# A change to a kernel

A Trainium2 kernel in Tile. Each change is traced through the code before it is run; then its result is given, and at the end why.

## The inputs

From the reference program:

~~~python
kernel_name = 'mk_gnn_ffn_d1_gnn_r8_7d8d88'
~~~

The reference program's inputs, by name, type and shape:

~~~text
x: float32 [1250, 512]
src: int32 [40000]
dst: int32 [40000]
L0_gnn_W1: float32 [512, 16]
L0_gnn_b1: float32 [16]
L0_gnn_W2: float32 [16, 512]
L0_gnn_b2: float32 [512]
L0_ffn_Wr: float32 [512, 8]
L0_ffn_br: float32 [8]
L0_ffn_W1: float32 [8, 512, 256]
L0_ffn_b1: float32 [8, 256]
L0_ffn_W2: float32 [8, 256, 512]
L0_ffn_b2: float32 [8, 512]
~~~

## The kernel

This version passes the check below.

~~~python
from contextlib import ExitStack
import concourse.bass as bass
import concourse.tile as tile
from concourse import mybir
from concourse.masks import make_identity
from concourse._compat import with_exitstack
F32 = mybir.dt.float32
F32R = mybir.dt.float32r
BF16 = mybir.dt.bfloat16
F16 = mybir.dt.float16
I32 = mybir.dt.int32
AF = mybir.ActivationFunctionType
ALU = mybir.AluOpType
AX = mybir.AxisListType
PSUM = bass.MemoryType.PSUM
DRAM = bass.MemoryType.DRAM
P = 125
NT = 10
N = P * NT
NCH = 320
BLOCKS = [(0, 128, 8), (128, 128, 12), (256, 64, 4)]
SPANS = [(0, 64, 6, 8), (64, 128, 8, 6), (128, 256, 12, 4), (256, 320, 4, 8)]
G = 16
ROFF = [0, 8, 20]
NREL = 24
PADL = 6
BW = 636
D = 512
KD = D // 128
F = 16
NE = 8
H = 256
EPS = 1e-5
LNC = [(0, 500), (500, 1000), (1000, 1250)]
C_R, C_W, C_M = F, F + NE, F + NE + F + 1
NA = C_M + 1
NS = 17
NS0 = 14
KZ = 66
NX = NA - C_R
NW = D + NX
@with_exitstack
def gnn_ffn_kernel(
    ctx: ExitStack,
    tc: tile.TileContext,
    x: bass.AP,
    xT: bass.AP,
    src: bass.AP,
    dst: bass.AP,
    g_w1: bass.AP,
    g_b1: bass.AP,
    g_w2: bass.AP,
    g_b2: bass.AP,
    f_wr: bass.AP,
    f_br: bass.AP,
    f_w1: bass.AP,
    f_b1: bass.AP,
    f_w2: bass.AP,
    f_b2: bass.AP,
    out: bass.AP,
):
    nc = tc.nc
    V = nc.vector
    A = nc.scalar
    MM = nc.tensor.matmul
    ctx.enter_context(tc.manual_schedule())
    ctx.enter_context(nc.allow_low_precision(reason="whole numbers, exact in their types"))
    const = ctx.enter_context(tc.tile_pool(name="const", bufs=1))
    dram = ctx.enter_context(tc.tile_pool(name="dram", bufs=1, space=DRAM))
    res = ctx.enter_context(tc.tile_pool(name="res", bufs=1))
    ps = ctx.enter_context(tc.tile_pool(name="ps", bufs=1, space=PSUM))
    build = ExitStack()
    wtile = const.tile([128, 512], BF16, name="wtile")
    V.memset(wtile, 0.0)
    act0 = const.tile([128, 1], F32, name="act0")
    V.memset(act0, 1.0)
    A.activation(act0, act0, AF.Sqrt)
    def keep_warm(dest, n):
        for _ in range(n):
            MM(dest, wtile[:, :128], wtile[:, :dest.shape[1]], start=True, stop=True)
    pwarm = ps.tile([128, 512], F32, name="pwarm", tag="A", bufs=3)
    keep_warm(pwarm, 11)
    idx = {}
    for name, a in (("src", src), ("dst", dst)):
        idx[name] = const.tile([128, 3, P], I32, name=f"idx_{name}")
        nc.sync.dma_start(idx[name][:, 0:2, :],
                          a[64 * P:].rearrange("(b q p) -> q b p", b=2, p=P))
        nc.sync.dma_start(idx[name][:, 2, :], a[:128 * P].rearrange("(q p) -> q p", p=P))
    wa = const.tile([128, KD, NA], F32, name="wa")
    w17 = res.tile([F + 1, D], F32, name="w17", tag="junk")
    nc.sync.dma_start(w17[:F], g_w2)
    nc.sync.dma_start(w17[F:], g_b2[None, :])
    nc.sync.dma_start(wa[:, :, :F], g_w1.rearrange("(k p) f -> p k f", p=128))
    nc.sync.dma_start(wa[:, :, C_R:C_W], f_wr.rearrange("(k p) e -> p k e", p=128))
    xs = res.tile([P, NT, D], F32, name="xs")
    xTs = res.tile([128, KD, N], F32, name="xTs", tag="xw")
    for name, T in (("T", 0), ("x", 0), ("T", 1), ("x", 1), ("x", 2), ("T", 2), ("x", 3), ("x", 4)):
        if name == "x":
            nc.sync.dma_start(xs[:, 2 * T:2 * T + 2, :],
                              x[250 * T:250 * T + 250].rearrange("(p j) d -> p j d", j=2))
        else:
            n0, n1 = LNC[T]
            nc.sync.dma_start(xTs[:, :, n0:n1], xT[:, :, n0:n1])
    w1 = res.tile([128, NE, KD, H], F32, name="w1")
    for e in range(NE):
        nc.sync.dma_start(w1[:, e], f_w1[e].rearrange("(k p) h -> p k h", p=128))
    ident = const.tile([128, 128], F32, name="ident")
    make_identity(nc, ident)
    identb = const.tile([128, 128], BF16, name="identb")
    A.copy(identb, ident)
    iota16 = const.tile([128, 128, G], BF16, name="iota16")
    nc.gpsimd.iota(iota16, pattern=[[1, 128], [0, G]], base=0, channel_multiplier=0,
                   allow_small_or_imprecise_dtypes=True)
    ones512 = const.tile([128, 128], F32, name="ones512")
    nc.gpsimd.memset(ones512, 1.0 / D)
    nc.gpsimd.memset(wa[:, :, C_M:], 1.0 / D)
    lim = const.tile([128, 3], F32, name="lim")
    nc.gpsimd.memset(lim[:, 1:2], 11.0)
    nc.gpsimd.memset(lim[:64, 0:1], 5.0)
    nc.gpsimd.memset(lim[64:, 0:1], 7.0)
    nc.gpsimd.memset(lim[:64, 2:3], 3.0)
    nc.gpsimd.memset(lim[64:, 2:3], 8192.0)
    one = const.tile([128, 1], F32, name="one")
    nc.gpsimd.memset(one, 1.0)
    eps = const.tile([128, 1], F32, name="eps")
    nc.gpsimd.memset(eps, EPS)
    onesb = const.tile([128, 128], BF16, name="onesb")
    nc.gpsimd.memset(onesb, 1.0)
    iota_x = const.tile([128, BW], F16, name="iota_x")
    nc.gpsimd.iota(iota_x, pattern=[[1, BW]], base=-PADL, channel_multiplier=0,
                   allow_small_or_imprecise_dtypes=True)
    iota_row = const.tile([128, 128], F32, name="iota_row")
    nc.gpsimd.iota(iota_row, pattern=[[1, 128]], base=0, channel_multiplier=0,
                   allow_small_or_imprecise_dtypes=True)
    iota_p = const.tile([128, 1], F32, name="iota_p")
    nc.gpsimd.iota(iota_p, pattern=[[0, 1]], base=0, channel_multiplier=1,
                   allow_small_or_imprecise_dtypes=True)
    iota_pi = const.tile([128, 1], I32, name="iota_pi")
    nc.gpsimd.iota(iota_pi, pattern=[[0, 1]], base=0, channel_multiplier=1)
    ta = const.tile([P, 2, NT], F32, name="ta")
    nc.gpsimd.iota(ta[:, 0].rearrange("p (T j) -> p T j", j=2), pattern=[[0, 5], [1, 2]],
                   base=1, channel_multiplier=2, allow_small_or_imprecise_dtypes=True)
    nc.gpsimd.iota(ta[:, 1].rearrange("p (T j) -> p T j", j=2), pattern=[[1, 5], [0, 2]],
                   base=0, channel_multiplier=0, allow_small_or_imprecise_dtypes=True)
    iota128 = const.tile([P, NS, NT], F32, name="iota128")
    nc.gpsimd.iota(iota128, pattern=[[128, NS], [0, NT]], base=0, channel_multiplier=0,
                   allow_small_or_imprecise_dtypes=True)
    gb1 = const.tile([P, F], F32, name="gb1")
    br = const.tile([P, NE], F32, name="br")
    wraw = const.tile([KZ, NW], F32, name="wraw")
    fbr = const.tile([3 * NE, H + D], F32, name="fbr")
    def late_loads():
        nc.sync.dma_start(gb1, g_b1[None, :].to_broadcast([P, F]))
        nc.sync.dma_start(br, f_br[None, :].to_broadcast([P, NE]))
        for i in range(4):
            nc.sync.dma_start(wraw[16 * i:16 * i + 16, :D], g_w2)
        nc.sync.dma_start(wraw[64:66, :D], g_b2[None, :].to_broadcast([2, D]))
        for i in range(3):
            nc.sync.dma_start(fbr[NE * i:NE * i + NE, :H], f_b1)
            nc.sync.dma_start(fbr[NE * i:NE * i + NE, H:], f_b2)
    def split_index(pool, i, name):
        half = pool.tile([128, 3, P], I32, name=f"half_{name}", tag=f"t0{name}")
        V.tensor_scalar(half, i, 1, None, op0=ALU.arith_shift_right)
        q = pool.tile([128, 3, P], I32, name=f"q_{name}", tag=f"t1{name}")
        V.tensor_scalar(q, half, 8389.0, None, op0=ALU.mult)
        par = pool.tile([128, 3, P], I32, name=f"par_{name}")
        V.tensor_scalar(par, i, 1, None, op0=ALU.bitwise_and)
        V.tensor_scalar(q, q, 20, None, op0=ALU.arith_shift_right)
        return half, q, par
    def index_lo(pool, half, q, name):
        lo = pool.tile([128, 3, P], BF16, name=f"lo_{name}")
        V.scalar_tensor_tensor(lo, q, -float(P), half, op0=ALU.mult, op1=ALU.add)
        return lo
    def index_hi(pool, q, par, name):
        hi = pool.tile([128, 3, P], BF16, name=f"hi_{name}")
        V.scalar_tensor_tensor(hi, q, 2.0, par, op0=ALU.mult, op1=ALU.add)
        return hi
    def by_edge(pool, v, name, dt):
        p_ = ps.tile([P, NCH], v.dtype, name=f"pe_{name}", tag="m", bufs=3)
        for b in range(3):
            m0, n, _ = BLOCKS[b]
            nc.tensor.transpose(p_[:, m0:m0 + n], v[:n, b, :],
                                (identb if v.dtype == BF16 else ident)[:n, :n])
        v_ = pool.tile([P, NCH], dt, name=f"e_{name}")
        A.copy(v_, p_)
        return v_
    def bc(v, n=F):
        return v[:, :, None].to_broadcast([P, NT, n])
    phc = res.tile([P, NT, NA], F32, name="phc")
    ss = res.tile([P, NT], F32, name="ss")
    a2 = res.tile([P, NT, F + 1], F32, name="a2")
    V.memset(a2[:, :, F:], 1.0)
    x1 = res.tile([P, 2, NT], F32, name="x1")
    r1 = res.tile([P, 2, NT], F32, name="r1")
    sc = res.tile([P, NT], F32, name="sc")
    dinv = r1[:, 0]
    dinv2 = res.tile([P, NT], F32, name="dinv2")
    b1d = res.tile([P, NT, F], F32, name="b1d")
    Cp = build.enter_context(tc.tile_pool(name="Cp", bufs=1))
    C = [Cp.tile([128, 10 * W, n], BF16, name=f"C{b}") for b, (m0, n, W) in enumerate(BLOCKS)]
    B = [Cp.tile([n, BW], BF16, name=f"B{b}") for b, (m0, n, W) in enumerate(BLOCKS)]
    cnt = [Cp.tile([n, W // 2, 2], BF16, name=f"cnt{b}") for b, (m0, n, W) in enumerate(BLOCKS)]
    wk = build.enter_context(tc.tile_pool(name="wk", bufs=1))
    flag = wk.tile([1, 1], I32, name="flag")
    edges = ExitStack()
    ed = edges.enter_context(tc.tile_pool(name="ed", bufs=1))
    half, q, par = split_index(ed, idx["src"], "f")
    lo = index_lo(ed, half, q, "f")
    e_lo = by_edge(ed, lo, "lo", BF16)
    pw = ps.tile([128, KD, F + 1], F32, name="pw", tag="m", bufs=3)
    for k in range(KD):
        nc.tensor.transpose(pw[:, k, :], w17[:, k * 128:(k + 1) * 128], ident[:F + 1, :F + 1])
    A.copy(wa[:, :, C_W:C_M], pw)
    pc = ps.tile([128, C_M], F32, name="pc", tag="m", bufs=3)
    for k in range(KD):
        MM(pc, ones512, wa[:, k, :C_M], start=(k == 0), stop=(k == KD - 1))
    keep_warm(pwarm, 4)
    dmin = ed.tile([128, 3], I32, name="dmin")
    V.tensor_reduce(dmin, idx["dst"], axis=AX.X, op=ALU.min)
    dm2 = ed.tile([128, 3], I32, name="dm2")
    V.tensor_scalar(dm2, dmin, 1, None, op0=ALU.arith_shift_right)
    nd20 = ed.tile([128, 3], F32, name="nd20")
    V.tensor_scalar(nd20, dm2, -20.0, None, op0=ALU.mult)
    hi = index_hi(ed, q, par, "f")
    rel10 = ed.tile([128, 3, P], BF16, name="rel10")
    for b in range(3):
        A.activation(rel10[:, b], idx["dst"][:, b], AF.Identity, scale=10.0, bias=nd20[:, b:b + 1])
    cb = ed.tile([128, 3, P], BF16, name="cb")
    V.tensor_add(cb, rel10, hi)
    e_cb = by_edge(ed, cb, "cb", BF16)
    V.tensor_sub(wa[:, :, :C_M], wa[:, :, :C_M], pc[:, None, :].to_broadcast([128, KD, C_M]))
    olo = [ed.tile([P, 128, G], BF16, name=f"olo{i}") for i in range(2)]
    ocb = [ed.tile([P, 120, G], BF16, name=f"ocb{i}") for i in range(2)]
    for i in range(2):
        nc.gpsimd.memset(olo[i][:, P:, :], 0.0)
    nc.gpsimd.memset(C[0][:, 60:80, 0:64], 0.0)
    late_loads()
    groups = []
    for m0, m1, W, nb in SPANS:
        b = [i for i, (a, n, _) in enumerate(BLOCKS) if a <= m0 < a + n][0]
        groups += [(g, W, nb, b) for g in range(m0, m1, G)]
    def onehots(i):
        g, W, nb, b = groups[i]
        V.tensor_tensor(olo[i % 2][:, :P, :], e_lo[:, None, g:g + G].to_broadcast([P, P, G]),
                        iota16[:P, :P, :], op=ALU.is_equal)
        V.tensor_tensor(ocb[i % 2][:, :10 * W, :],
                        e_cb[:, None, g:g + G].to_broadcast([P, 10 * W, G]),
                        iota16[:P, :10 * W, :], op=ALU.is_equal)
    def counts(i, warm=0):
        g, W, nb, b = groups[i]
        for s in range(0, G, nb):
            n = min(nb, G - s)
            pb = ps.tile([128, n, 10 * W], F32, name=f"pb{g}_{s}", tag="A", bufs=3)
            if s == 0:
                keep_warm(pb.rearrange("p c n -> p (c n)"), warm)
            for c in range(n):
                MM(pb[:, c, :], olo[i % 2][:, :, s + c], ocb[i % 2][:, :10 * W, s + c],
                   start=True, stop=True)
            mo = g + s - BLOCKS[b][0]
            A.copy(C[b][:, :10 * W, mo:mo + n], pb.rearrange("p c n -> p n c"))
    xw = wk.tile([NA, N], F32, name="xw")
    phs = {}
    nx0 = ed.tile([P, NT], F32, name="nx0")
    for t in range(0, NT, 2):
        nc.gpsimd.tensor_scalar(nx0[:, t:t + 2], xs[:, t:t + 2, 0], -1.0, None, op0=ALU.mult)
    def ln_w1(i):
        c, k = divmod(i, KD)
        n0, n1 = LNC[c]
        if k == 0:
            phs[c] = ps.tile([NA, 512], F32, name=f"ph{c}", tag="ph")
        MM(phs[c][:, :n1 - n0], wa[:, k, :], xTs[:, k, n0:n1], start=(k == 0), stop=(k == KD - 1))
        if k == KD - 1:
            A.copy(xw[:, n0:n1], phs[c][:, :n1 - n0])
    def ln_turn():
        pt = ps.tile([P, NT, NA], F32, name="pt", tag="pa")
        for t in range(NT):
            nc.tensor.transpose(pt[:, t, :], xw[:, t * P:t * P + P], ident[:NA, :NA])
        A.copy(phc, pt)
    junk = res.tile([P, D], F32, name="junk", tag="junk")
    def ln_square(t):
        A.activation(junk, xs[:, t, :], AF.Square, bias=nx0[:, t:t + 1], accum_out=ss[:, t:t + 1])
    dm2f = ed.tile([128, 3], F32, name="dm2f")
    def count_rel(b, pcnt):
        m0, n, W = BLOCKS[b]
        ohr = ed.tile([P, W, n], BF16, name=f"ohr{b}", tag=("t0f", "ohr", "t1f")[b])
        V.tensor_tensor(
            ohr[:, :W, :n].rearrange("p w (g i) -> p w g i", i=G),
            e_rel[:, m0:m0 + n].rearrange("p (g i) -> p g i", i=G)[:, None].to_broadcast(
                [P, W, n // G, G]),
            iota16[:P, 0:10 * W:10, None, :].to_broadcast([P, W, n // G, G]), op=ALU.is_equal)
        for r in range(W):
            c = ROFF[b] + r
            MM(pcnt[:n, c:c + 1], ohr[:, r, :n], onesb[:P, :1], start=True, stop=True)
        A.copy(cnt[b].rearrange("p r j -> p (r j)"), pcnt[:n, ROFF[b]:ROFF[b] + W])
        V.tensor_scalar(B[b], iota_x[:n], dm2f[:n, b:b + 1], None, op0=ALU.is_equal)
    def window_ops(t):
        for b, (m0, n, W) in enumerate(BLOCKS):
            for r in range(W // 2):
                o = PADL + P * t - r
                yield b, r, B[b][:n, o:o + 128]
    def degree(pdeg, t):
        ops = list(window_ops(t))
        for i, (b, r, lhsT) in enumerate(ops):
            MM(pdeg[:, t, :], lhsT, cnt[b][:, r, :], start=(i == 0), stop=(i == len(ops) - 1))
    h3 = [wk.tile([P, NT, 3, F], BF16, name=f"h3_{i}") for i in range(2)]
    hf = wk.tile([P, NT, F], F32, name="hf")
    rest = wk.tile([P, NT, F], F32, name="rest")
    pa = {}
    y3s = {}
    JOBS = [(0, 0, 4), (0, 4, 8), (1, 0, 4), (1, 4, 8), (1, 8, 12), (2, 0, 4)]
    def first_parts():
        yield V.tensor_mul(h3[0][:, :, 0, :], phc[:, :, :F], bc(sc))
        yield V.tensor_mul(hf, phc[:, :, :F], bc(sc))
        yield V.tensor_sub(rest, hf, h3[0][:, :, 0, :])
        yield V.tensor_copy(h3[0][:, :, 1, :], rest)
        yield V.tensor_sub(h3[0][:, :, 2, :], rest, h3[0][:, :, 1, :])
    def window_sums(layer, q):
        b, r0, r1 = JOBS[q]
        n = BLOCKS[b][1]
        py = ps.tile([128, 10, 3, F], F32, name=f"py{layer}_{q}", tag="m", bufs=3)
        for r in range(r0, r1):
            for h in range(NT):
                MM(py[:n, r - r0].rearrange("p c f -> p (c f)"), C[b][:P, r * 10 + h, :],
                   h3[layer][:, h].rearrange("p c f -> p (c f)"), start=(h == 0),
                   stop=(h == NT - 1))
        return py
    def window_parts(layer, q, py):
        b, r0, r1 = JOBS[q]
        n, nr = BLOCKS[b][1], r1 - r0
        y = wk.tile([128, 4, F], F32, name=f"y{layer}_{q}", tag="y", bufs=2)
        y3 = wk.tile([128, 4, 3, F], BF16, name=f"y3{layer}_{q}", tag="y3", bufs=3)
        V.tensor_reduce(y[:n, :nr], py[:n, :nr].rearrange("p r c f -> p r f c"), axis=AX.X,
                        op=ALU.add)
        V.tensor_copy(y3[:n, :nr, 0, :], y[:n, :nr])
        V.tensor_sub(y[:n, :nr], y[:n, :nr], y3[:n, :nr, 0, :])
        V.tensor_copy(y3[:n, :nr, 1, :], y[:n, :nr])
        V.tensor_sub(y3[:n, :nr, 2, :], y[:n, :nr], y3[:n, :nr, 1, :])
        y3s[layer, q] = y3
    def combine(layer, q):
        b, r0, r1 = JOBS[q]
        n = BLOCKS[b][1]
        if q == 0:
            pa[layer] = ps.tile([128, 5, 2, 3, F], F32, name=f"pa{layer}", tag="pa")
        for r in range(r0, r1, 2):
            for t in range(5):
                o = PADL + P * t - r // 2
                MM(pa[layer][:, t].rearrange("p j c f -> p (j c f)"), B[b][:n, o:o + 128],
                   y3s[layer, q][:n, r - r0:r - r0 + 2].rearrange("p j c f -> p (j c f)"),
                   start=(q == 0 and r == r0 and t == 0), stop=False, skip_group_check=True)
    def loops(layer):
        MM(pa[layer].rearrange("p t j c f -> p (t j c f)"), identb[:P],
           h3[layer].rearrange("p t c f -> p (t c f)"), start=False, stop=True,
           skip_group_check=True)
        V.tensor_reduce(hf, pa[layer][:P].rearrange("p t j c f -> p (t j) f c"), axis=AX.X,
                        op=ALU.add)
    dm = ed.tile([P, NT], F32, name="dm")
    wid = ed.tile([128, 3], F32, name="wid")
    dmax = ed.tile([128, 3], F32, name="dmax")
    py = {}
    for i in range(len(groups)):
        onehots(i)
        if i == 0:
            for k in range(KD):
                ln_w1(k)
        counts(i)
        if i == 2:
            e_rel = by_edge(ed, rel10, "rel", BF16)
            V.tensor_copy(dm2f, dm2)
            V.tensor_reduce(dmax, idx["dst"], axis=AX.X, op=ALU.max)
            V.scalar_tensor_tensor(wid, dm2, -2.0, dmax, op0=ALU.mult, op1=ALU.add)
            V.tensor_tensor(wid, wid, lim, op=ALU.is_gt)
            pv = ps.tile([1, 3], F32, name="pv", tag="m", bufs=3)
            MM(pv, one, wid, start=True, stop=True)
        if i == 3:
            V.tensor_reduce(flag, pv, axis=AX.X, op=ALU.max)
        if 1 <= i <= 8:
            ln_w1(i + 3)
        if 1 <= i <= NT:
            ln_square(i - 1)
        if i in (3, 4, 5):
            if i == 3:
                pcnt = ps.tile([128, NREL], F32, name="pcnt", tag="m", bufs=3)
            count_rel(i - 3, pcnt)
        if i == 9:
            ln_turn()
        if 6 <= i <= 10:
            if i == 6:
                pdeg = ps.tile([128, 5, 2], F32, name="pdeg", tag="m", bufs=3)
            degree(pdeg, i - 6)
        if i == 11:
            V.tensor_scalar(x1[:, 0], pdeg[:P].rearrange("p t j -> p (t j)"), 1.0, None,
                            op0=ALU.add)
            V.tensor_add(dm, phc[:, :, C_M], nx0)
            V.tensor_mul(dm, dm, dm)
            V.scalar_tensor_tensor(ss, dm, -float(D), ss, op0=ALU.mult, op1=ALU.add)
            V.tensor_scalar(x1[:, 1], ss, 1.0 / D, EPS, op0=ALU.mult, op1=ALU.add)
            A.activation(r1, x1, AF.Sqrt)
        if i == 12:
            V.reciprocal(r1, r1)
            V.tensor_mul(sc, r1[:, 0], r1[:, 1])
            parts = first_parts()
            for _ in range(2):
                next(parts)
        if i == 13:
            for _ in parts:
                pass
        if 14 <= i <= 18:
            py[i - 14] = window_sums(0, i - 14)
        if 15 <= i <= 19:
            window_parts(0, i - 15, py[i - 15])
        if 16 <= i:
            combine(0, i - 16)
        if i == 16:
            V.tensor_mul(dinv2, dinv, dinv)
            V.tensor_mul(b1d, gb1[:, None, :].to_broadcast([P, NT, F]), bc(dinv))
    py[5] = window_sums(0, 5)
    combine(0, 4)
    window_parts(0, 5, py[5])
    combine(0, 5)
    loops(0)
    edges.close()
    w2 = res.tile([128, NE, 2, D], F32, name="w2", tag="xw")
    for e in range(NE):
        nc.sync.dma_start(w2[:, e], f_w2[e].rearrange("(m p) o -> p m o", p=128))
    V.tensor_mul(hf, hf, bc(dinv2))
    V.tensor_add(hf, hf, b1d)
    V.tensor_scalar(h3[1][:, :, 0, :], hf, 0.0, None, op0=ALU.max)
    V.scalar_tensor_tensor(rest, hf, 0.0, h3[1][:, :, 0, :], op0=ALU.max, op1=ALU.subtract)
    V.tensor_copy(h3[1][:, :, 1, :], rest)
    V.tensor_sub(h3[1][:, :, 2, :], rest, h3[1][:, :, 1, :])
    py = {0: window_sums(1, 0)}
    for q in range(6):
        if q < 5:
            py[q + 1] = window_sums(1, q + 1)
        window_parts(1, q, py[q])
        if q:
            combine(1, q - 1)
    combine(1, 5)
    loops(1)
    V.tensor_mul(a2[:, :, :F], hf, bc(dinv))
    def general_path():
        with ExitStack() as gs:
            ga = gs.enter_context(tc.tile_pool(name="ga", bufs=1))
            gw = gs.enter_context(tc.tile_pool(name="gw", bufs=2))
            eg = {}
            for name in ("src", "dst"):
                half, q, par = split_index(ga, idx[name], f"g{name}")
                lo = index_lo(ga, half, q, f"g{name}")
                hi = index_hi(ga, q, par, f"g{name}")
                eg[name] = (by_edge(ga, lo, f"glo{name}", F32),
                            by_edge(ga, hi, f"ghi{name}", F32))
            def onehots(name, m, dt):
                lo, hi = eg[name]
                o = gw.tile([P, P], dt, name=f"o{name}{m}", tag=f"o{name}{dt}")
                V.tensor_scalar(o, iota_row[:P, :P], lo[:, m:m + 1], None, op0=ALU.is_equal)
                oh = gw.tile([P, NT], dt, name=f"oh{name}{m}", tag=f"oh{name}{dt}")
                V.tensor_scalar(oh, iota_row[:P, :NT], hi[:, m:m + 1], None, op0=ALU.is_equal)
                return o, oh
            pdeg = ps.tile([P, NT], F32, name="gpdeg", tag="ph")
            for m in range(NCH):
                o, oh = onehots("dst", m, BF16)
                MM(pdeg, o, oh, start=(m == 0), stop=(m == NCH - 1))
            gd = ga.tile([P, NT], F32, name="gd")
            V.tensor_scalar(gd, pdeg, 1.0, None, op0=ALU.add)
            A.activation(gd, gd, AF.Sqrt)
            V.reciprocal(gd, gd)
            V.tensor_mul(sc, gd, r1[:, 1])
            hs = ga.tile([P, NT, F], F32, name="ghs")
            V.tensor_mul(hs, phc[:, :, :F], bc(sc))
            h3 = ga.tile([P, NT, 3, F], BF16, name="gh3")
            rest = ga.tile([P, NT, F], F32, name="grest")
            for layer in range(2):
                V.tensor_copy(h3[:, :, 0, :], hs)
                V.tensor_sub(rest, hs, h3[:, :, 0, :])
                V.tensor_copy(h3[:, :, 1, :], rest)
                V.tensor_sub(h3[:, :, 2, :], rest, h3[:, :, 1, :])
                acc = ps.tile([P, NT, F], F32, name=f"gacc{layer}", tag="pa")
                for m in range(NCH):
                    o, oh = onehots("src", m, BF16)
                    pT = ps.tile([P, P], BF16, name=f"pT{layer}_{m}", tag="m", bufs=3)
                    nc.tensor.transpose(pT, o, identb[:P, :P])
                    oT = gw.tile([P, P], BF16, name=f"oT{layer}_{m}", tag="oT")
                    A.copy(oT, pT)
                    pg = ps.tile([P, NT, 3 * F], F32, name=f"pg{layer}_{m}", tag="A", bufs=3)
                    MM(pg.rearrange("p t f -> p (t f)"), oT, h3.rearrange("p t c f -> p (t c f)"),
                       start=True, stop=True)
                    pick = gw.tile([P, NT, 3 * F], F32, name=f"pick{layer}_{m}", tag="pick")
                    V.tensor_mul(pick, pg, bc(oh, 3 * F))
                    msg = gw.tile([P, F], F32, name=f"msg{layer}_{m}", tag="msg")
                    V.tensor_reduce(msg, pick.rearrange("p t (c f) -> p f c t", c=3), axis=AX.XY,
                                    op=ALU.add)
                    od, odh = onehots("dst", m, F32)
                    put = gw.tile([P, NT, F], F32, name=f"put{layer}_{m}", tag="put")
                    V.tensor_mul(put, bc(odh), msg[:, None, :].to_broadcast([P, NT, F]))
                    MM(acc.rearrange("p t f -> p (t f)"), od, put.rearrange("p t f -> p (t f)"),
                       start=(m == 0), stop=(m == NCH - 1))
                V.tensor_add(hs, acc, hs)
                V.tensor_mul(hs, hs, bc(gd))
                if layer == 0:
                    V.tensor_add(hs, hs, gb1[:, None, :].to_broadcast([P, NT, F]))
                    V.scalar_tensor_tensor(hs, hs, 0.0, bc(gd), op0=ALU.max, op1=ALU.mult)
            V.tensor_copy(a2[:, :, :F], hs)
    general = nc.values_load(flag[0:1, 0:1], min_val=0, max_val=1)
    with tc.If(general > 0):
        general_path()
    build.close()
    rt = ctx.enter_context(tc.tile_pool(name="rt", bufs=1))
    fp = ctx.enter_context(tc.tile_pool(name="fp", bufs=2))
    dd = dram.tile([N, D], F32, name="dd")
    MASK = -4096
    def high(dest, v):
        V.tensor_scalar(dest.bitcast(I32), v.bitcast(I32), MASK, None, op0=ALU.bitwise_and)
    pwT = ps.tile([128, KD, KZ], F32, name="pwT", tag="m", bufs=3)
    for k in range(KD):
        nc.tensor.transpose(pwT[:, k, :], wraw[:, k * 128:(k + 1) * 128], ident[:KZ, :KZ])
    wT = rt.tile([128, KD, KZ], F32, name="wT")
    A.copy(wT, pwT)
    pwr = ps.tile([KZ, NX], F32, name="pwr", tag="m", bufs=3)
    for k in range(KD):
        MM(pwr, wT[:, k, :], wa[:, k, C_R:], start=(k == 0), stop=(k == KD - 1))
    A.copy(wraw[:, D:], pwr)
    isl = rt.tile([KZ, 3], F32, name="isl")
    isi = rt.tile([KZ, 2], I32, name="isi")
    V.tensor_scalar(isi[:, 0:1], iota_pi[:KZ], 4, None, op0=ALU.arith_shift_right)
    V.tensor_scalar(isi[:, 1:2], isi[:, 0:1], 1, None, op0=ALU.bitwise_and)
    V.tensor_scalar(isl[:, 0:1], iota_p[:KZ], 65.0, None, op0=ALU.is_equal)
    V.tensor_tensor(isl[:, 1:2], isl[:, 0:1], isi[:, 1:2], op=ALU.add)
    V.tensor_scalar(isl[:, 2:3], isl[:, 1:2], -1.0, 1.0, op0=ALU.mult, op1=ALU.add)
    wh = rt.tile([KZ, NW], F32, name="wh")
    high(wh, wraw)
    wl = rt.tile([KZ, NW], F32, name="wl")
    V.tensor_sub(wl, wraw, wh)
    V.tensor_scalar(wh, wh, isl[:, 2:3], None, op0=ALU.mult)
    wst = rt.tile([KZ, NW], F32R, name="wst")
    V.scalar_tensor_tensor(wst, wl, isl[:, 1:2], wh, op0=ALU.mult, op1=ALU.add)
    fbp = rt.tile([3 * NE, 3, H + D], BF16, name="fbp")
    fbx = rt.tile([3 * NE, H + D], F32, name="fbx")
    V.tensor_copy(fbp[:, 0], fbr)
    V.tensor_sub(fbx, fbr, fbp[:, 0])
    V.tensor_copy(fbp[:, 1], fbx)
    V.tensor_sub(fbp[:, 2], fbx, fbp[:, 1])
    isb = rt.tile([3 * NE, 4], F32, name="isb")
    V.tensor_scalar(isb[:, 0:1], iota_p[:3 * NE], float(NE), None, op0=ALU.is_ge)
    V.tensor_scalar(isb[:, 1:2], iota_p[:3 * NE], float(2 * NE), None, op0=ALU.is_ge)
    V.tensor_tensor(isb[:, 2:3], isb[:, 0:1], isb[:, 1:2], op=ALU.add)
    V.scalar_tensor_tensor(isb[:, 3:4], isb[:, 2:3], -float(NE), iota_p[:3 * NE], op0=ALU.mult,
                           op1=ALU.add)
    fb3 = rt.tile([3 * NE, H + D], BF16, name="fb3")
    fsel = rt.tile([3 * NE, 3], F32, name="fsel")
    V.tensor_scalar(fsel, iota_row[:3 * NE, :3], isb[:, 2:3], None, op0=ALU.is_equal)
    V.tensor_scalar(fb3, fbp[:, 0], fsel[:, 0:1], None, op0=ALU.mult)
    for i in (1, 2):
        V.scalar_tensor_tensor(fb3, fbp[:, i], fsel[:, i:i + 1], fb3, op0=ALU.mult, op1=ALU.add)
    reset = rt.tile([P, NE, NT], BF16, name="reset")
    V.memset(reset, 1.0)
    V.memset(reset[:, :, 0:1], 0.0)
    tri = rt.tile([P, 128], BF16, name="tri")
    V.tensor_scalar(tri, iota_row[:P], iota_p[:P], -1.0, op0=ALU.is_le, op1=ALU.mult)
    ones9 = rt.tile([128, NE + 1], F32, name="ones9")
    V.memset(ones9, 1.0)
    nti = rt.tile([128, NE + 1], I32, name="nti")
    V.memset(nti, 0)
    z = rt.tile([P, NT, KZ], F32, name="z")
    V.memset(z[:, :, 64:66], 1.0)
    a2b = a2[:, :, None, :F].to_broadcast([P, NT, 2, F])
    zh = z[:, :, 0:32].rearrange("p t (i f) -> p t i f", i=2)
    V.tensor_scalar(zh.bitcast(I32), a2b.bitcast(I32), MASK, None, op0=ALU.bitwise_and)
    V.tensor_sub(z[:, :, 32:64].rearrange("p t (i f) -> p t i f", i=2), a2b, zh)
    zT = rt.tile([KZ, NT, P], F32R, name="zT")
    pax = ps.tile([P, NT, NX], F32, name="pax", tag="pa")
    for t0 in range(0, NT, 4):
        n = min(4, NT - t0)
        pz = ps.tile([KZ, 4, P], F32, name=f"pzT{t0}", tag="m", bufs=3)
        for i in range(n):
            nc.tensor.transpose(pz[:, i, :], z[:, t0 + i, :], ident[:P, :P])
        A.copy(zT[:, t0:t0 + n, :], pz[:, :n, :])
    for t in range(NT):
        MM(pax[:, t, :], zT[:, t, :], wst[:, D:], start=True, stop=True)
    for t in range(NT):
        po = ps.tile([P, D], F32, name=f"pz{t}", tag="A", bufs=3)
        MM(po, zT[:, t, :], wst[:, :D], start=True, stop=True)
        if t % 2 == 0:
            dt_ = fp.tile([P, 2, D], F32, name=f"dt{t}", tag="dt", bufs=3)
        A.copy(dt_[:, t % 2], po)
        if t % 2:
            T = t // 2
            nc.sync.dma_start(dd[250 * T:250 * T + 250].rearrange("(p j) d -> p j d", j=2), dt_)
        if t == 4:
            qf = rt.tile([P, NT, F + 1], F32, name="qf")
            V.scalar_tensor_tensor(qf, phc[:, :, C_W:C_M], 2.0, pax[:, :, NE:NE + F + 1],
                                   op0=ALU.mult, op1=ALU.add)
            lg = rt.tile([P, NT, NE], F32, name="lg")
            V.tensor_add(lg, pax[:, :, :NE], phc[:, :, C_R:C_W])
            V.tensor_mul(qf, qf, a2)
            sd = rt.tile([P, NT], F32, name="sd")
            V.tensor_reduce(sd, qf, axis=AX.X, op=ALU.add)
            V.tensor_add(sd, sd, ss)
            A.activation(sd, sd, AF.Sqrt, scale=1.0 / D, bias=eps[:P])
    bs = rt.tile([P, NT, NE], F32, name="bs")
    V.tensor_mul(bs, br[:, None, :].to_broadcast([P, NT, NE]), bc(sd, NE))
    V.tensor_add(lg, lg, bs)
    best = rt.tile([P, NT], F32, name="best")
    V.tensor_reduce(best, lg, axis=AX.X, op=ALU.max)
    key = rt.tile([P, NT, NE], F32, name="key")
    V.tensor_tensor(key, lg, bc(best, NE), op=ALU.is_equal)
    V.scalar_tensor_tensor(key, key, -float(NE), iota_row[:P, None, :NE].to_broadcast([P, NT, NE]),
                           op0=ALU.mult, op1=ALU.add)
    V.tensor_reduce(best, key, axis=AX.X, op=ALU.min)
    mask = rt.tile([P, NE, NT], BF16, name="mask")
    V.tensor_tensor(mask.rearrange("p e t -> p t e"), key, bc(best, NE), op=ALU.is_equal)
    run = rt.tile([P, NE, NT], BF16, name="run")
    V.tensor_tensor_scan(run.rearrange("p e t -> p (e t)"), reset.rearrange("p e t -> p (e t)"),
                         mask.rearrange("p e t -> p (e t)"), 0.0, op0=ALU.mult, op1=ALU.add)
    pn = ps.tile([128, NE], F32, name="pn", tag="m", bufs=3)
    MM(pn, onesb[:P], run[:, :, NT - 1], start=True, stop=True)
    prk = ps.tile([128, NE, NT], F32, name="prk", tag="m", bufs=3)
    MM(prk.rearrange("p e t -> p (e t)"), onesb[:P], run.rearrange("p e t -> p (e t)"),
       start=True, stop=False)
    MM(prk.rearrange("p e t -> p (e t)"), tri, mask.rearrange("p e t -> p (e t)"),
       start=False, stop=True)
    ni = rt.tile([128, NE], I32, name="ni")
    V.tensor_scalar(ni, pn, 127.0, None, op0=ALU.add)
    V.tensor_scalar(nti[:, 1:], ni, 7, None, op0=ALU.arith_shift_right)
    base = rt.tile([128, NE + 1], F32, name="base")
    V.tensor_tensor_scan(base, ones9, nti, 0.0, op0=ALU.mult, op1=ALU.add)
    slot = rt.tile([P, NE, NT], F32, name="slot")
    V.scalar_tensor_tensor(slot, base[:P, :NE, None].to_broadcast([P, NE, NT]), 128.0, prk[:P],
                           op0=ALU.mult, op1=ALU.add)
    V.tensor_mul(slot, slot, mask)
    sl = rt.tile([P, NT], F32, name="sl")
    V.tensor_reduce(sl, slot.rearrange("p e t -> p t e"), axis=AX.X, op=ALU.add)
    sli = rt.tile([P, 2, NT], I32, name="sli")
    V.tensor_copy(sli[:, 0], sl)
    V.tensor_scalar(sli[:, 1], sli[:, 0], 127, None, op0=ALU.bitwise_and)
    slb = rt.tile([P, NT], BF16, name="slb")
    V.tensor_copy(slb, sli[:, 1])
    V.tensor_sub(sl, sl, sli[:, 1])
    ohr = rt.tile([P, 128, NT], BF16, name="ohr")
    V.tensor_tensor(ohr, slb[:, None, :].to_broadcast([P, 128, NT]), iota16[:P, :, :NT],
                    op=ALU.is_equal)
    oht = rt.tile([P, NS, NT], F32, name="oht")
    V.tensor_tensor(oht, sl[:, None, :].to_broadcast([P, NS, NT]), iota128, op=ALU.is_equal)
    tv = rt.tile([P, 2, NS, NT], BF16, name="tv")
    for i in range(2):
        V.tensor_mul(tv[:, i], oht, ta[:, i, None, :].to_broadcast([P, NS, NT]))
    ptk = ps.tile([128, 2, NS], F32, name="ptk", tag="m", bufs=3)
    for t in range(NT):
        MM(ptk.rearrange("p a s -> p (a s)"), ohr[:, :, t],
           tv[:, :, :, t].rearrange("p a s -> p (a s)"), start=(t == 0), stop=(t == NT - 1))
    ge = rt.tile([128, NS, NE], F32, name="ge")
    V.tensor_tensor(ge, iota_row[:, :NS, None].to_broadcast([128, NS, NE]),
                    base[:, None, 1:].to_broadcast([128, NS, NE]), op=ALU.is_ge)
    ej = rt.tile([128, NS], F32, name="ej")
    V.tensor_reduce(ej, ge, axis=AX.X, op=ALU.add)
    tk = rt.tile([128, 2, NS], F32, name="tk")
    V.tensor_copy(tk, ptk)
    tok = rt.tile([128, NS], F32, name="tok")
    V.scalar_tensor_tensor(tok, tk[:, 1], 250.0, tk[:, 0], op0=ALU.mult, op1=ALU.add)
    gix = rt.tile([128, NS], I32, name="gix")
    V.tensor_scalar(gix, tok, -1.0, 0.0, op0=ALU.add, op1=ALU.max)
    V.tensor_scalar(ej, ej, float(NE - 1), None, op0=ALU.min)
    eji = rt.tile([1, NS + 3], I32, name="eji")
    V.tensor_copy(eji[:, :NS], ej[0:1])
    V.tensor_copy(eji[:, NS:NS + 1], base[0:1, NE:])
    bsel = rt.tile([3 * NE, NS, 128], BF16, name="bsel")
    bs0 = rt.tile([3 * NE, NS], BF16, name="bs0")
    V.tensor_scalar(bs0, ej[:3 * NE], isb[:, 3:4], None, op0=ALU.is_equal)
    A.copy(bsel, bs0[:, :, None].to_broadcast([3 * NE, NS, 128]))
    emp = rt.tile([128, NS], F32, name="emp")
    V.tensor_scalar(emp, tok, 0.0, 8192.0, op0=ALU.is_equal, op1=ALU.mult)
    six = rt.tile([128, NS], I32, name="six")
    V.scalar_tensor_tensor(six, tok, -1.0, emp, op0=ALU.add, op1=ALU.add)
    scatters = []
    S = {}
    def gather(j):
        for name, a in (("xg", x), ("dg", dd)):
            S[name, j] = fp.tile([128, D], F32, name=f"{name}{j}", tag=name,
                                 bufs=5 if name == "xg" else 3)
            nc.gpsimd.indirect_dma_start(
                out=S[name, j], out_offset=None, in_=a,
                in_offset=bass.IndirectOffsetOnAxis(ap=gix[:, j:j + 1], axis=0))
    def norm_a(j):
        xg = S["xg", j]
        mu = fp.tile([128, 2], F32, name=f"mu{j}", tag="mu", bufs=3)
        V.scalar_tensor_tensor(xg, xg, 1.0, S["dg", j], op0=ALU.mult, op1=ALU.add,
                               accum_out=mu[:, 0:1])
        V.tensor_scalar(mu[:, 1:2], mu[:, 0:1], -1.0 / D, None, op0=ALU.mult)
        jk = fp.tile([128, D], F32, name=f"jk{j}", tag="jk")
        rs = fp.tile([128, 1], F32, name=f"rs{j}", tag="rs", bufs=3)
        A.activation(jk, xg, AF.Square, bias=mu[:, 1:2], accum_out=rs)
        A.activation(rs, rs, AF.Sqrt, scale=1.0 / D, bias=eps)
        S["mu", j], S["rs", j] = mu, rs
    def norm_b(j):
        rs = S["rs", j]
        V.reciprocal(rs, rs)
        xn = fp.tile([128, D], F32, name=f"xn{j}", tag="xn")
        V.tensor_scalar(xn, S["xg", j], S["mu", j][:, 1:2], rs, op0=ALU.add, op1=ALU.mult)
        S["xn", j] = xn
    def turn_x(j):
        pt = ps.tile([128, KD, 128], F32, name=f"pt{j}", tag="A", bufs=3)
        for k in range(KD):
            nc.tensor.transpose(pt[:, k, :], S["xn", j][:, k * 128:(k + 1) * 128], ident)
        S["xnT", j] = fp.tile([128, KD, 128], F32, name=f"xnT{j}", tag="xnT")
        A.copy(S["xnT", j], pt)
    def layer1(j):
        S["e", j] = e = nc.tensor.value_load(eji[0:1, j:j + 1], min_val=0, max_val=NE - 1)
        p1 = ps.tile([128, H], F32, name=f"p1{j}", tag="m", bufs=3)
        MM(p1, bsel[:, j, :], fb3[:, :H], start=True, stop=False)
        for k in range(KD):
            MM(p1, S["xnT", j][:, k, :], w1[:, bass.ds(e, 1), k, :], start=False,
               stop=(k == KD - 1))
        S["h", j] = fp.tile([128, H], F32, name=f"h{j}", tag="h")
        A.activation(S["h", j], p1, AF.Relu)
    def turn_h(j):
        p_ = ps.tile([128, 2, 128], F32, name=f"ph{j}", tag="m", bufs=3)
        for m in range(2):
            nc.tensor.transpose(p_[:, m, :], S["h", j][:, m * 128:(m + 1) * 128], ident)
        S["hT", j] = fp.tile([128, 2, 128], F32, name=f"hT{j}", tag="hT")
        A.copy(S["hT", j], p_)
    def layer2(j):
        p2 = ps.tile([128, D], F32, name=f"p2{j}", tag="A", bufs=3)
        MM(p2, bsel[:, j, :], fb3[:, H:], start=True, stop=False)
        for m in range(2):
            MM(p2, S["hT", j][:, m, :], w2[:, bass.ds(S["e", j], 1), m, :], start=False,
               stop=(m == 1))
        ot = fp.tile([128, D], F32, name=f"ot{j}", tag="ot", bufs=3)
        V.tensor_add(ot, S["xg", j], p2)
        s_ = nc.gpsimd.indirect_dma_start(
            out=out, out_offset=bass.IndirectOffsetOnAxis(ap=six[:, j:j + 1], axis=0),
            in_=ot, in_offset=None, bounds_check=N - 1, oob_is_err=False)
        for o in scatters:
            tc.declare_no_dep(s_.ins, o.ins, reason="rows of other tokens")
        scatters.append(s_)
    def ffn(j0, j1):
        def on(f, j):
            if j0 <= j < j1:
                f(j)
        for j in range(j0 - 4, j1):
            on(gather, j + 4)
            on(norm_a, j + 3)
            on(norm_b, j + 2)
            on(turn_x, j + 1)
            on(turn_h, j)
            on(layer1, j + 1)
            on(layer2, j)
    ffn(0, NS0)
    more = nc.values_load(eji[0:1, NS:NS + 1], min_val=0, max_val=NS)
    with tc.If(more > NS0):
        ffn(NS0, NS)
_INS = [
    "x", "xT", "src", "dst", "L0_gnn_W1", "L0_gnn_b1", "L0_gnn_W2", "L0_gnn_b2", "L0_ffn_Wr",
    "L0_ffn_br", "L0_ffn_W1", "L0_ffn_b1", "L0_ffn_W2", "L0_ffn_b2",
]
def kernel(**inputs):
    import numpy as np
    import concourse.bacc as bacc
    from concourse.bass_utils import run_bass_kernel_spmd
    nc = bacc.Bacc("TRN2", target_bir_lowering=False, num_devices=1)
    x = np.asarray(inputs["x"]).reshape(5, P, 2, KD, 128)
    inputs = dict(inputs, xT=x.transpose(4, 3, 0, 2, 1).reshape(128, KD, NT * P))
    arrays, args = {}, []
    for name in _INS:
        a = np.ascontiguousarray(inputs[name])
        arrays[f"in_{name}"] = a
        args.append(nc.dram_tensor(f"in_{name}", a.shape, mybir.dt.from_np(a.dtype),
                                   kind="ExternalInput").ap())
    out = nc.dram_tensor("out", (N, D), F32, kind="ExternalOutput").ap()
    with tile.TileContext(nc) as tc:
        gnn_ffn_kernel(tc, *args, out)
    r = run_bass_kernel_spmd(nc, [arrays], core_ids=[0])
    return r.results[0]["out"]
~~~

## The check

Each version is built for the chip and then run in the instruction-level simulator with its race detector on. The run must end, and the outputs must be finite and agree with the reference within bounds. A version can fail by a data race, a semaphore race, a deadlock, NaN or inf, wrong values, a read of memory that it has not written, or a refusal by the build. The simulator fills memory that was never written with NaN and refuses most reads of bytes that still belong to an earlier tile. Tile gives a tile its slot at its first write; tiles of one tag take their slots in the order in which the code first writes them, while other ready work may be reordered; a deadlock over slots is found when the kernel is built.

## Change 1, to the kernel above

~~~diff
--- before.py
+++ after.py
@@ -239,13 +239,26 @@
     for m0, m1, W, nb in SPANS:
         b = [i for i, (a, n, _) in enumerate(BLOCKS) if a <= m0 < a + n][0]
         groups += [(g, W, nb, b) for g in range(m0, m1, G)]
-    def onehots(i):
+    chains = []
+    def step(n):
+        for _ in range(n):
+            while chains:
+                c = chains.pop(0)
+                try:
+                    next(c)
+                except StopIteration:
+                    continue
+                chains.insert(min(2, len(chains)), c)
+                break
+    def onehots(i, n):
         g, W, nb, b = groups[i]
         V.tensor_tensor(olo[i % 2][:, :P, :], e_lo[:, None, g:g + G].to_broadcast([P, P, G]),
                         iota16[:P, :P, :], op=ALU.is_equal)
+        step(n)
         V.tensor_tensor(ocb[i % 2][:, :10 * W, :],
                         e_cb[:, None, g:g + G].to_broadcast([P, 10 * W, G]),
                         iota16[:P, :10 * W, :], op=ALU.is_equal)
+        step(n)
     def counts(i, warm=0):
         g, W, nb, b = groups[i]
         for s in range(0, G, nb):
@@ -306,14 +319,24 @@
     hf = wk.tile([P, NT, F], F32, name="hf")
     rest = wk.tile([P, NT, F], F32, name="rest")
     pa = {}
-    y3s = {}
     JOBS = [(0, 0, 4), (0, 4, 8), (1, 0, 4), (1, 4, 8), (1, 8, 12), (2, 0, 4)]
-    def first_parts():
+    def first_parts(pdeg):
+        yield V.tensor_scalar(x1[:, 0], pdeg[:P].rearrange("p t j -> p (t j)"), 1.0, None,
+                              op0=ALU.add)
+        yield V.tensor_add(dm, phc[:, :, C_M], nx0)
+        yield V.tensor_mul(dm, dm, dm)
+        yield V.scalar_tensor_tensor(ss, dm, -float(D), ss, op0=ALU.mult, op1=ALU.add)
+        V.tensor_scalar(x1[:, 1], ss, 1.0 / D, EPS, op0=ALU.mult, op1=ALU.add)
+        yield A.activation(r1, x1, AF.Sqrt)
+        yield V.reciprocal(r1, r1)
+        yield V.tensor_mul(sc, r1[:, 0], r1[:, 1])
         yield V.tensor_mul(h3[0][:, :, 0, :], phc[:, :, :F], bc(sc))
         yield V.tensor_mul(hf, phc[:, :, :F], bc(sc))
         yield V.tensor_sub(rest, hf, h3[0][:, :, 0, :])
         yield V.tensor_copy(h3[0][:, :, 1, :], rest)
         yield V.tensor_sub(h3[0][:, :, 2, :], rest, h3[0][:, :, 1, :])
+        yield V.tensor_mul(dinv2, dinv, dinv)
+        yield V.tensor_mul(b1d, gb1[:, None, :].to_broadcast([P, NT, F]), bc(dinv))
     def window_sums(layer, q):
         b, r0, r1 = JOBS[q]
         n = BLOCKS[b][1]
@@ -327,16 +350,16 @@
     def window_parts(layer, q, py):
         b, r0, r1 = JOBS[q]
         n, nr = BLOCKS[b][1], r1 - r0
-        y = wk.tile([128, 4, F], F32, name=f"y{layer}_{q}", tag="y", bufs=2)
-        y3 = wk.tile([128, 4, 3, F], BF16, name=f"y3{layer}_{q}", tag="y3", bufs=3)
-        V.tensor_reduce(y[:n, :nr], py[:n, :nr].rearrange("p r c f -> p r f c"), axis=AX.X,
-                        op=ALU.add)
-        V.tensor_copy(y3[:n, :nr, 0, :], y[:n, :nr])
-        V.tensor_sub(y[:n, :nr], y[:n, :nr], y3[:n, :nr, 0, :])
-        V.tensor_copy(y3[:n, :nr, 1, :], y[:n, :nr])
-        V.tensor_sub(y3[:n, :nr, 2, :], y[:n, :nr], y3[:n, :nr, 1, :])
-        y3s[layer, q] = y3
-    def combine(layer, q):
+        y = wk.tile([128, 4, F], F32, name=f"y{layer}_{q}", tag="y", bufs=4)
+        y3 = wk.tile([128, 4, 3, F], BF16, name=f"y3{layer}_{q}", tag="y3", bufs=4)
+        yield V.tensor_reduce(y[:n, :nr], py[:n, :nr].rearrange("p r c f -> p r f c"), axis=AX.X,
+                              op=ALU.add)
+        yield V.tensor_copy(y3[:n, :nr, 0, :], y[:n, :nr])
+        yield V.tensor_sub(y[:n, :nr], y[:n, :nr], y3[:n, :nr, 0, :])
+        yield V.tensor_copy(y3[:n, :nr, 1, :], y[:n, :nr])
+        yield V.tensor_sub(y3[:n, :nr, 2, :], y[:n, :nr], y3[:n, :nr, 1, :])
+        combine(layer, q, y3)
+    def combine(layer, q, y3):
         b, r0, r1 = JOBS[q]
         n = BLOCKS[b][1]
         if q == 0:
@@ -345,7 +368,7 @@
             for t in range(5):
                 o = PADL + P * t - r // 2
                 MM(pa[layer][:, t].rearrange("p j c f -> p (j c f)"), B[b][:n, o:o + 128],
-                   y3s[layer, q][:n, r - r0:r - r0 + 2].rearrange("p j c f -> p (j c f)"),
+                   y3[:n, r - r0:r - r0 + 2].rearrange("p j c f -> p (j c f)"),
                    start=(q == 0 and r == r0 and t == 0), stop=False, skip_group_check=True)
     def loops(layer):
         MM(pa[layer].rearrange("p t j c f -> p (t j c f)"), identb[:P],
@@ -356,13 +379,14 @@
     dm = ed.tile([P, NT], F32, name="dm")
     wid = ed.tile([128, 3], F32, name="wid")
     dmax = ed.tile([128, 3], F32, name="dmax")
-    py = {}
     for i in range(len(groups)):
-        onehots(i)
+        onehots(i, 1 if i < 14 else 2)
         if i == 0:
-            for k in range(KD):
-                ln_w1(k)
+            ln_w1(0)
+            ln_w1(1)
         counts(i)
+        for k in {0: (2,), 1: (3, 4)}.get(i, (i + 3,) if i <= 8 else ()):
+            ln_w1(k)
         if i == 2:
             e_rel = by_edge(ed, rel10, "rel", BF16)
             V.tensor_copy(dm2f, dm2)
@@ -373,8 +397,6 @@
             MM(pv, one, wid, start=True, stop=True)
         if i == 3:
             V.tensor_reduce(flag, pv, axis=AX.X, op=ALU.max)
-        if 1 <= i <= 8:
-            ln_w1(i + 3)
         if 1 <= i <= NT:
             ln_square(i - 1)
         if i in (3, 4, 5):
@@ -388,36 +410,13 @@
                 pdeg = ps.tile([128, 5, 2], F32, name="pdeg", tag="m", bufs=3)
             degree(pdeg, i - 6)
         if i == 11:
-            V.tensor_scalar(x1[:, 0], pdeg[:P].rearrange("p t j -> p (t j)"), 1.0, None,
-                            op0=ALU.add)
-            V.tensor_add(dm, phc[:, :, C_M], nx0)
-            V.tensor_mul(dm, dm, dm)
-            V.scalar_tensor_tensor(ss, dm, -float(D), ss, op0=ALU.mult, op1=ALU.add)
-            V.tensor_scalar(x1[:, 1], ss, 1.0 / D, EPS, op0=ALU.mult, op1=ALU.add)
-            A.activation(r1, x1, AF.Sqrt)
-        if i == 12:
-            V.reciprocal(r1, r1)
-            V.tensor_mul(sc, r1[:, 0], r1[:, 1])
-            parts = first_parts()
-            for _ in range(2):
-                next(parts)
-        if i == 13:
-            for _ in parts:
-                pass
-        if 14 <= i <= 18:
-            py[i - 14] = window_sums(0, i - 14)
-        if 15 <= i <= 19:
-            window_parts(0, i - 15, py[i - 15])
-        if 16 <= i:
-            combine(0, i - 16)
-        if i == 16:
-            V.tensor_mul(dinv2, dinv, dinv)
-            V.tensor_mul(b1d, gb1[:, None, :].to_broadcast([P, NT, F]), bc(dinv))
-    py[5] = window_sums(0, 5)
-    combine(0, 4)
-    window_parts(0, 5, py[5])
-    combine(0, 5)
+            chains.append(first_parts(pdeg))
+        for q in {15: (0,), 16: (1, 2), 17: (3,), 18: (4,), 19: (5,)}.get(i, ()):
+            chains.append(window_parts(0, q, window_sums(0, q)))
+    step(99)
     loops(0)
+    pwarm = ps.tile([128, 512], F32, name="pwarm1", tag="A", bufs=3)
+    keep_warm(pwarm, 12)
     edges.close()
     w2 = res.tile([128, NE, 2, D], F32, name="w2", tag="xw")
     for e in range(NE):
@@ -428,14 +427,10 @@
     V.scalar_tensor_tensor(rest, hf, 0.0, h3[1][:, :, 0, :], op0=ALU.max, op1=ALU.subtract)
     V.tensor_copy(h3[1][:, :, 1, :], rest)
     V.tensor_sub(h3[1][:, :, 2, :], rest, h3[1][:, :, 1, :])
-    py = {0: window_sums(1, 0)}
     for q in range(6):
-        if q < 5:
-            py[q + 1] = window_sums(1, q + 1)
-        window_parts(1, q, py[q])
-        if q:
-            combine(1, q - 1)
-    combine(1, 5)
+        chains.append(window_parts(1, q, window_sums(1, q)))
+        step(4)
+    step(99)
     loops(1)
     V.tensor_mul(a2[:, :, :F], hf, bc(dinv))
     def general_path():
~~~

### Trace

1. Hunks in order.
- `onehots(i, n)` gains two `step(n)` calls; `step` advances Python generators held in `chains`, round-robin over the first three.
- `first_parts(pdeg)` absorbs the i == 11, 12, 13, 16 VectorE work: `x1`, `dm`, `ss`, `r1`, `sc`, `h3[0]`, `dinv2`, `b1d`.
- `window_parts` becomes a generator; tags `y`, `y3` go to `bufs=4`; it ends with `combine`.
- `combine` takes `y3` directly; `pa` keeps tag "pa", one slot.
- `ln_w1` calls are redistributed (tag "ph").
- Layer 0: `window_sums` at i = 15, 16 (two), 17, 18, 19 (tag "m", 3 slots); `step(99)`; new `pwarm1` on tag "A".
- Layer 1: append, `step(4)`, final `step(99)`.

2. `ln_w1`: i=0 issues 0, 1, 2; i=1 issues 3, 4; i=2..8 issue 5..11. All twelve come once and ascending; `A.copy(xw...)` of chunk 0 at index 3 precedes `ph1` at index 4. `ln_turn` at i=9 finds `xw` complete.

3. Is `h3[0]` fully traced before `window_sums(0, 0)`? `groups` has 4+4+8+4 = 20 entries. `first_parts` (F) is appended at the end of i=11 and has 14 yields. i=12: 2 steps; i=13: 2; i=14: 4; i=15: 4; total 12 before `window_sums(0, 0)` at the end of i=15. The yields are: 1 `x1[:,0]`, 2-4 `dm`/`ss`, 5 Sqrt, 6 reciprocal, 7 `sc`, 8-12 the `h3[0]` parts. Yield 12 is `V.tensor_sub(h3[0][:, :, 2, :], ...)`, so the count fits with no step to spare. Its inputs: `ss` completes at i=10 (`ln_square(9)`), `pdeg` at i=10, `phc` at i=9.

4. Layer 0 schedule. Each W needs 5 yields (reduce, copy, sub, copy, sub) plus a sixth `next` that issues `combine` and stops; after a stop the same step advances the next chain.
- i=16, list [F, W0]: F13, W0 reduce, F14, W0 copy. Then `window_sums(0,1)`, `(0,2)`; list [F, W0, W1, W2].
- i=17: F stops and W0.3 runs → [W1, W2, W0]; W1 reduce; W2 reduce; W0.4 → [W1, W2, W0]. Append W3.
- i=18: W1.2 → [W2, W0, W1, W3]; W2.2; W0.5; W1.3 → [W2, W0, W1, W3]. Append W4.
- i=19: W2.3 → [W0, W1, W2, W3, W4]; W0 combines, W1.4 → [W2, W3, W1, W4]; W2.4 → [W3, W1, W2, W4]; W3 reduce → [W1, W2, W3, W4]. Then `window_sums(0,5)`, append W5.
- `step(99)`: W1.5, W2.5, W3.2, then W1 and W2 combine, W3.3, W4 reduce, W5 reduce, and so on until the list is empty.

5. Tag "m" has 3 slots. Which tile does each `py` displace? Earlier holders: `pv` is read at i=3, `pcnt` by i=5, `pdeg` at F1 (i=12). `py0`, `py1`, `py2` take the three slots at i=15, 16. `py3` (i=17): the reduces of `py0`, `py1`, `py2` are all traced. `py4` (i=18): live is `py3` only, since W3's reduce comes at i=19. `py5` (i=19): `py3` reduce is traced, `py4` is live. At most two unread tiles exist at any layer-0 allocation (`py3` and `py4` at i=18), so no slot waits on a later instruction.

6. Tags `y`, `y3`, 4 slots each. `y` first writes come in order 0, 1, 2, 3; `y4` is written in `step(99)` after W0-W2 finished. `y3_0..3` fill four slots; `y3_4` is first written after the combines of W0, W1, W2 are traced on TensorE. `y3_5` likewise. No cycle. The growth is 2×256 + 384 bytes per partition; the total is not formed here, and the growth is small.

7. `combine` order and PSUM bits. `pa[layer]` is created under `if q == 0`, and W0 combines first (i=19). `pa` is 480 fp32, one bank; only the first matmul has `start=True`. The Trainium skill, "PSUM — Partial Sum Buffer", states that this clears the written-bits over the bank for the written quadrants, so later matmuls overwrite where the bit is clear and add where set; t=1..4 use disjoint columns and all 128 partitions. The slot's earlier tile `pt` was copied out at i=9. Other matmuls between combines target other tiles. `loops(0)` follows `step(99)`, which drains every chain.

8. Layer 1, list empty at start.
- q0: W0.1-4. 
- q1: [W0, W1]: W0.5, W1.1, W0 combines then W1.2, W1.3.
- q2: [W1, W2]: W1.4, W2.1, W1.5, W2.2.
- q3: [W1, W2, W3]: W1 combines, W2.3, W3.1, W2.4, W3.2 → [W2, W3].
- q4: W2.5, W3.3, W4.1, W2 combines then W3.4 → [W4, W3].
- q5: [W4, W3, W5]: W4.2, W3.5, W5.1, W4.3; the rest drains.
Each `py` is reduced within the four steps after its allocation, so one slot of "m" is pending at most. At most three `y`/`y3` tiles are live. q=0 combines first, after `loops(0)` read `pa0` into `hf`.

9. Moved names. `dinv2`, `b1d` are written at i=16 from `r1[:, 0]` after the reciprocal (yield 6); `gb1` is loaded by `late_loads()` earlier; their readers come after `loops(0)`. `dm` is a closure name bound before the loop, in pool `ed`, last used at i=13, before `edges.close()`. `hf` is written at yield 9 and read at yield 10, ahead of `loops(0)`. The loop variable `q` shadows the index tile `q`, whose last use, `index_hi`, precedes the loop.

10. `pwarm1`: [128, 512] fp32, tag "A", same size and bufs as `pwarm`. The last `pb` tiles are read by `A.copy` traced at i=19, so a slot frees. `keep_warm` reads `wtile`, memset at the start, and nothing reads the result. Two live tiles take separate banks, so the VectorE reduce of `pa0` meets no collision. The bank count stays 3+3+1+1 = 8. No explicit semaphore is added or removed.

11. Weighing. No certain fault appears. The riskiest new access is `window_sums(0, 0)` reading `h3[0]` at i=15; `onehots(i, 1 if i < 14 else 2)` gives 2+2+4+4 = 12 steps, which traces the last write just ahead of it. The next risk is the three-slot tag "m" with the delayed reduces of `py3`, `py4`: in strict rotation `py5` follows `py2`, already read. The version is expected to pass.

Verdict before the run: it passes the check (chance of passing: 85 in 100).

### Result

The version passed the check.

## Why change 1 passed

A near version deadlocked:

~~~text
DeadlockException: Deadlock detected!
Tile y0_4_1135 (needed by I-1137, InstTensorReduce from kernel.py::355) is waiting for a slot of tag 'y' of pool 'wk' (bufs=3); all of that tag's slots are held by y0_1_981, y0_2_985, y0_3_1055.
If the tiles on a line above must be live at the same time, raise bufs= for their tag or give some of them another tag.
  line 763, in kernel: with tile.TileContext(nc) as tc:
~~~

From that version to this one:

~~~diff
--- before.py
+++ after.py
@@ -249,5 +249,5 @@
                 except StopIteration:
                     continue
-                chains.append(c)
+                chains.insert(min(2, len(chains)), c)
                 break
     def onehots(i, n):
@@ -351,6 +351,6 @@
         b, r0, r1 = JOBS[q]
         n, nr = BLOCKS[b][1], r1 - r0
-        y = wk.tile([128, 4, F], F32, name=f"y{layer}_{q}", tag="y", bufs=3)
-        y3 = wk.tile([128, 4, 3, F], BF16, name=f"y3{layer}_{q}", tag="y3", bufs=3)
+        y = wk.tile([128, 4, F], F32, name=f"y{layer}_{q}", tag="y", bufs=4)
+        y3 = wk.tile([128, 4, 3, F], BF16, name=f"y3{layer}_{q}", tag="y3", bufs=4)
         yield V.tensor_reduce(y[:n, :nr], py[:n, :nr].rearrange("p r c f -> p r f c"), axis=AX.X,
                               op=ALU.add)
~~~

The weakest place is tag "y". The change interleaves the `window_parts` chains on VectorE, so a `y` tile holds its slot from its `tensor_reduce` to the fifth yield, `tensor_sub(y3[:n, :nr, 2, :], ...)`. Earlier the five ops ran consecutively and `bufs=2` sufficed.

The rule comes from the message: a first write waits for a free slot of its tag. The Trainium skill, "PSUM — Partial Sum Buffer", states that the VectorE queue is strict FIFO, so last reads queued behind that write cannot free the slot. The message shows that the build did not move those reads ahead of the write in this kernel, which runs under `tc.manual_schedule()`.

With `chains.append(c)` and `bufs=3`, the steps at i=19 are job 1's third op, job 2's third, job 0's `combine` with job 3's second, then job 4's reduce. `y0_1`, `y0_2` and `y0_3` are unfinished when `y0_4` needs a slot, as the message says. The build finds this deadlock, so no program results.

`chains.insert(min(2, len(chains)), c)` rotates only the first three chains. Job 3's reduce moves to i=19, after `y0_0` is done, and job 4's follows the `combine` of jobs 1 and 2. At most three `y` tiles are live, and `bufs=4` leaves one spare. By hand count (not run), `append` with `bufs=4` would stall at `y0_5`, with four tiles held.

On a chip. No chip run of this version is shown, and a pass in the simulator leaves that open.

The trace in hindsight. Steps 4 and 6 decided it: the hand-run chain order puts the first write of `y0_4` after jobs 0 to 2 finish. Step 6 did not name `chains.insert(min(2, len(chains)), c)` as the line that produces this order. Step 11 ranked `h3[0]` and tag "m" as riskiest, while the near version broke on tag "y". "In strict rotation `py5` follows `py2`" in step 11 was a guess about slot choice; step 5's count of at most two unread tiles makes it unnecessary. The pass settles the SBUF total left unformed in step 6 and the 12-step fit of step 3, for the build and simulator only.

To carry over. When a change interleaves several instruction chains on one in-order engine, run the interleaving by hand. At each first write of a tagged tile, count the tiles of that tag whose last read comes later, and compare the count with `bufs`; the rule that limits active chains matters as much as the slot count.
